# A change to a kernel

A Trainium2 kernel in raw Bass. Each change is traced through the code before it is run; then its result is given, and at the end why.

## The inputs

The reference program's inputs, by name, type and shape:

~~~text
L0_attn_x: float32 [2, 2048, 256]
L0_attn_ln_gamma: float32 [256]
L0_attn_ln_beta: float32 [256]
L0_attn_W_in: float32 [1024, 256]
L0_attn_conv_w: float32 [512, 1, 4]
L0_attn_conv_b: float32 [512]
L0_attn_W_out: float32 [256, 512]
L0_attn_A: float32 [16, 16]
L0_attn_Bm: float32 [16, 512]
L0_attn_Cm: float32 [16, 512]
L0_ffn_Wq: float32 [256, 512]
L0_ffn_bq: float32 [512]
L0_ffn_bn_gamma: float32 [64]
L0_ffn_bn_beta: float32 [64]
L0_ffn_sub_key0: float32 [32, 32]
L0_ffn_sub_key1: float32 [32, 32]
L0_ffn_expert_down: float32 [256, 256]
L0_ffn_expert_up: float32 [256, 256]
L1_attn_Wq: float32 [256, 256]
L1_attn_bq: float32 [256]
L1_attn_Wk: float32 [256, 256]
L1_attn_bk: float32 [256]
L1_attn_Wv: float32 [256, 256]
L1_attn_bv: float32 [256]
L1_attn_Wo: float32 [256, 256]
L1_attn_bo: float32 [256]
L1_ffn_gate_w: float32 [8, 256]
L1_ffn_gate_b: float32 [8]
L1_ffn_w1: float32 [8, 256, 1024]
L1_ffn_b1: float32 [8, 1024]
L1_ffn_w2: float32 [8, 1024, 256]
L1_ffn_b2: float32 [8, 256]
~~~

## The kernel

This version passes the check below. Parts that the changes do not touch are left out, as marked.

~~~python
from contextlib import ExitStack
import numpy as np
import concourse.bass as bass
from concourse import mybir
F32 = mybir.dt.float32
BF16 = mybir.dt.bfloat16
I32 = mybir.dt.int32
U32 = mybir.dt.uint32
ALU = mybir.AluOpType
ACT = mybir.ActivationFunctionType
AX_X = mybir.AxisListType.X
P = 128
BATCH, SEQ, D = 2, 2048, 256
# ... lines 14 to 18 left out
DC = D // P
# ... lines 20 to 37 left out
EXPERTS, FF, CAP = 8, 1024, 640
CT = CAP // P
FC = FF // P
SLOTS = EXPERTS * CAP
PARTS_Q = (0, 0, 1, 1, 0, 2)
PARTS_K = (0, 1, 0, 1, 2, 0)
def program(nc, inp, out):
    ctx = ExitStack()
    with ctx:
        def sem(name):
            return ctx.enter_context(nc.semaphore(name))
        def keep(name, shape, dt=F32):
            return ctx.enter_context(nc.sbuf_tensor(name, shape, dt))
        res = keep("res", [P, TILES, D])
        ident = keep("ident", [P, P])
# ... lines 53 to 63 left out
        with ExitStack() as c0:
            normT = c0.enter_context(nc.sbuf_tensor("normT", [P, DC, TOK], F32))
            with ExitStack() as c1:
                ssmT = c1.enter_context(nc.sbuf_tensor("ssmT", [P, DC, TOK], F32))
                norm_first(nc, sem, inp, res, normT, ssmT, ident, identb, weights)
                ssm(nc, sem, res, normT, ssmT, weights, keys, moe_in)
            product_keys(nc, sem, res, normT, ident, weights, keys)
# ... lines 71 to 73 left out
        with ExitStack() as c2:
            logits = c2.enter_context(nc.sbuf_tensor("logits", [P, TILES, EXPERTS], F32))
            places = Places(nc, sem, inp, c2)
            norm_project(nc, sem, inp, res, rows, ident, rowsT, v_pad, logits, places)
            operands = Operands(nc, sem, ahead, rowsT, v_pad)
            route(nc, sem, logits, weight, gather_at, scatter_at, places, operands, identb)
        with ExitStack() as c3:
            wo = c3.enter_context(nc.sbuf_tensor("wo", [P, DC, D], F32))
            attention(nc, sem, inp, res, operands, rows, scatter_at, moe_in, wo, ident, identb)
# ... lines 83 to 85 left out
            attention_out(nc, sem, res, ctxt, wo, ident, experts)
        moe(nc, sem, inp, res, weight, gather_at, moe_out, ident, out, experts)
# ... lines 88 to 97 left out
class Weights:
    def __init__(self, nc, sem, stack, inp):
        def sb(name, shape):
            return stack.enter_context(nc.sbuf_tensor("w_" + name, shape, F32, side="right"))
# ... lines 102 to 142 left out
def norm_first(nc, sem, inp, res, normT, ssmT, ident, identb, weights):
    x = inp["x"].rearrange("b (t p) d -> p (b t) d", p=P)
    with ExitStack() as c:
        def sb(name, shape, dt=F32):
            return c.enter_context(nc.sbuf_tensor("n1_" + name, shape, dt))
# ... lines 148 to 161 left out
        with nc.Block() as block:
            @block.sync
            def _(sp):
                for h in range(2):
                    sp.dma_start(res[:, h * SUB:(h + 1) * SUB, :], x[:, h * SUB:(h + 1) * SUB, :]).then_inc(x_in[h], 16)
                for t, src in ((ident, inp["c_ident"]), (gb, inp["gb"])):
                    sp.dma_start(t[:], src).then_inc(const_in, 16)
                with sp.Fori(1, BLOCKS // 2) as jj:
# ... lines 170 to 175 left out
            def _(pool):
                weights.clear(nc.gpsimd)
                with pool.Fori(0, BLOCKS // 2) as jj:
# ... lines 179 to 184 left out
            def _(dve):
# ... lines 186 to 189 left out
                def statistics(j, h, jj):
# ... lines 191 to 194 left out
                    if not isinstance(j, int) or j > 0:
# ... lines 196 to 223 left out
                def two_blocks(jj, final):
                    for h in range(2):
                        j = jj * 2 + h
                        if not (final and h):
# ... lines 228 to 230 left out
                with dve.Fori(0, BLOCKS // 2 - 1) as jj:
# ... lines 232 to 234 left out
            def _(pe):
# ... lines 236 to 238 left out
                with pe.Fori(0, BLOCKS // 2) as jj:
                    for h in range(2):
# ... lines 241 to 243 left out
                        for d in range(DC):
                            for s in range(SUB):
                                last = nc.tensor.transpose(ps[:, h, d, s * P:(s + 1) * P], xn[:, h, s, d * P:(d + 1) * P], ident[:])
# ... lines 247 to 249 left out
                        for d in range(DC):
                            for s in range(SUB):
                                last = nc.tensor.transpose(ps[:, h, DC + d, s * P:(s + 1) * P], x2[:, h, s, d * P:(d + 1) * P], ident[:])
                        last.then_inc(turned2, 1)
            @block.scalar
            def _(act):
                act.wait_ge(const_in, 32)
                nc.scalar.activation(identb[:], ident[:], ACT.Copy)
# ... lines 258 to 260 left out
                def two_blocks(jj, final):
                    for h in range(2):
                        j = jj * 2 + h
                        if not (final and h):
# ... lines 265 to 272 left out
                with act.Fori(0, BLOCKS // 2 - 1) as jj:
                    two_blocks(jj, False)
                two_blocks(BLOCKS // 2 - 1, True)
class KeyStats:
    def __init__(self, nc, sem, stack):
        def sb(name, shape):
            return stack.enter_context(nc.sbuf_tensor("ks_" + name, shape, F32, side="right"))
# ... lines 280 to 345 left out
def ssm(nc, sem, res, normT, ssmT, weights, keys, moe_in):
    w_in, w_ine, w_out, bmT = weights.w_in, weights.w_ine, weights.w_out, weights.bmT
    cm, own, cw, pw, inner = weights.cm, weights.own, weights.cw, weights.pw, weights.inner
    with ExitStack() as c:
        def sb(name, shape, dt=F32):
            return c.enter_context(nc.sbuf_tensor("ss_" + name, shape, dt))
# ... lines 352 to 468 left out
        c_made, c_left, o_made, o_left = sem("mx_c_made"), sem("mx_c_left"), sem("mx_o_made"), sem("mx_o_left")
        own_ok = sem("mx_own_ok")
        halo_ok, conv_ok, gate_ok, silu_ok, y_ok = (sem("mx_" + n) for n in ("halo_ok", "conv_ok", "gate_ok", "silu_ok", "y_ok"))
        with nc.Block() as block:
            @block.tensor
            def _(pe):
# ... lines 475 to 487 left out
                def finish(j, more):
# ... lines 489 to 495 left out
                    for s in range(SUB):
                        pe.wait_ge(o_left, j * SUB + s + 1)
# ... lines 498 to 502 left out
                with pe.Fori(0, BLOCKS - 1) as j:
# ... lines 504 to 506 left out
            def _(act):
# ... lines 508 to 524 left out
                with act.Fori(0, BLOCKS) as j:
                    enter(j)
            @block.vector
            def _(dve):
                dve.nop().then_inc(o_made, 1)
                dve.nop().then_inc(c_left, 2)
                dve.nop().then_inc(o_left, 2)
# ... lines 532 to 548 left out
                def finish(j, more):
# ... lines 550 to 560 left out
                    for s in range(SUB):
                        dve.wait_ge(o_made, j * SUB + s + 2)
                        row = res[:, bass.ds(j * SUB + s, 1), :].rearrange("p a n -> p (a n)")
                        nc.vector.tensor_tensor(row, row, pC[:, s % 2, 0:D], ALU.add).then_inc(o_left, 1)
# ... lines 565 to 567 left out
                with dve.Fori(0, BLOCKS - 1) as j:
                    finish(j, True)
                finish(BLOCKS - 1, False)
def product_keys(nc, sem, res, normT, ident, weights, stats):
# ... lines 572 to 574 left out
    with ExitStack() as c:
        def sb(name, shape, dt=F32):
            return c.enter_context(nc.sbuf_tensor("pk_" + name, shape, dt))
# ... lines 578 to 587 left out
        both = sb("both", [P, 2, PK_HEADS])
# ... lines 589 to 598 left out
        pT = c.enter_context(nc.psum_tensor("pk_pT", [P, BLK], F32))
        pO = c.enter_context(nc.psum_tensor("pk_pO", [P, BLK], F32))
        turned = pT[:].rearrange("p (e t) -> p e t", e=DC)
        names = ("relay", "piece", "piece_out", "sq_ok", "n2_ok", "root_ok", "inv_ok", "sc_ok", "s_ok", "ex_ok", "search",
                 "a0_ok", "multiplied", "prod_ok", "summed", "wt_ok", "turn_ok", "gw_ok", "o_ok", "o_left")
        (relay, piece, piece_out, sq_ok, n2_ok, root_ok, inv_ok, sc_ok, s_ok, ex_ok, search,
         a0_ok, multiplied, prod_ok, summed, wt_ok, turn_ok, gw_ok, o_ok, o_left) = (sem("pk_" + n) for n in names)
        def rounds(engine, step):
            with engine.Fori(0, PAIRS // 4 - 1) as jj:
# ... lines 608 to 611 left out
        with nc.Block() as block:
            @block.tensor
            def _(pe):
# ... lines 615 to 618 left out
                pe.nop().then_inc(o_left, 1)
# ... lines 620 to 644 left out
                def step(n, b, i, final):
                    if i % 2 and not final:
                        norms(b + 2 + i // 2)
                    if i % 2 == 0 and not final:
                        pieces(b + 2 + i // 2, range(QCH))
                    if not (final and i >= 1):
# ... lines 651 to 653 left out
                    for t in range(2):
                        for e in range(DC):
                            last = nc.tensor.transpose(turned[:, e, t * P:(t + 1) * P], wt[:, t, e * P:(e + 1) * P], ident[:])
                    last.then_inc(turn_ok, 1)
                    pe.wait_ge(gw_ok, n + 2)
                    pe.wait_ge(o_left, n + 1)
# ... lines 660 to 664 left out
                    if i % 2 == 0 and not final:
# ... lines 666 to 677 left out
            def _(act):
                def queries(b, h):
                    if not isinstance(b, int) or b > 1:
# ... lines 681 to 686 left out
                    if not isinstance(b, int) or b > 0:
                        act.wait_ge(n2_ok, b)
                    nc.scalar.activation(qs[:], qn[:, h], ACT.Square).then_inc(sq_ok, 1)
                def roots(b, h):
                    act.wait_ge(n2_ok, b + 1)
                    if not isinstance(b, int) or b > 1:
                        act.wait_ge(inv_ok, b * 2 - 2)
                    nc.scalar.activation(nrm[:, h, :], pN[:, 0:SUB * SETS], ACT.Sqrt).then_inc(root_ok, 1)
                def gates(b, h):
                    if not isinstance(b, int) or b > 1:
# ... lines 697 to 700 left out
                def exps(k, slot):
                    act.wait_ge(s_ok, k + 2)
                    if not isinstance(k, int) or k > 1:
                        act.wait_ge(prod_ok, k * 2 - 2)
                    nc.scalar.activation(ex[:, slot], s_[:, slot], ACT.Exp).then_inc(ex_ok, 1)
                def step(n, b, i, final):
                    if i % 2 == 0 and not final:
                        queries(b + 2 + i // 2, i // 2)
                    if not (final and i >= 2):
                        exps(n + 2, i % 2)
                    if i % 2 and not final:
# ... lines 712 to 723 left out
            def _(pool):
                with pool.Fori(0, PAIRS // 2) as kk:
# ... lines 726 to 739 left out
            def _(dve):
# ... lines 741 to 750 left out
                def scale(k, b, h, slot):
                    dve.wait_ge(sc_ok, k + 1)
                    dve.wait_ge(inv_ok, b * 2 + 2)
                    if not isinstance(k, int) or k > 1:
# ... lines 755 to 820 left out
                def leave(n, b, h, p):
# ... lines 822 to 824 left out
                    nc.vector.tensor_tensor(gw[:], g[:, h, :, p * 2 * P:(p + 1) * 2 * P], turned, ALU.mult).then_inc(gw_ok, 1)
                def onto_res(n):
                    dve.wait_ge(o_ok, n + 2)
                    rows = res[:, bass.ds(n * 2, 2), :]
                    nc.vector.tensor_tensor(rows, rows, pO[:].rearrange("p (t d) -> p t d", t=2), ALU.add).then_inc(o_left, 1)
                def step(n, b, i, final):
                    after = not (final and i == 3)
                    if after:
                        pair = Search(n + 1, (i + 1) % 2)
                        pair.best()
                    if not (final and i >= 2):
# ... lines 836 to 840 left out
                    if after:
                        pair.only_four()
                    add_heads(n, 0)
                    if after:
                        pair.mark()
                        pair.mask()
                    add_heads(n, 1)
                    add_last(n)
                    if after:
                        pair.sums()
                    leave(n, b + i // 2, i // 2, i % 2)
                    if after:
                        pair.shares()
                        pair.rest()
# ... lines 855 to 858 left out
                pair = Search(0, 0)
                pair.best()
                scale(1, 0, 0, 1)
                for stage in (pair.only_four, pair.mark, pair.mask, pair.sums, pair.shares, pair.rest):
                    stage()
                rounds(dve, step)
def norm_project(nc, sem, inp, res, rows, ident, rowsT, v_pad, logits, places):
    with ExitStack() as c:
        def sb(name, shape, dt=F32):
            return c.enter_context(nc.sbuf_tensor("pj_" + name, shape, dt))
# ... lines 869 to 873 left out
        xT = sb("xT", [P, 2, DC, BLK])
        w = [sb("w" + n, [P, DC, D]) for n in "qk"]
        wv = sb("wv", [P, DC, D + EXPERTS])
        b = [sb("b" + n, [P, 2]) for n in "qk"]
        bv = sb("bv", [P, D])
        gate_b = sb("gate_b", [P, EXPERTS])
        cos = sb("cos", [P, BATCH, SEQ])
        sin = sb("sin", [P, BATCH, SEQ])
        turn = sb("turn", [P, 4, BLK])
# ... lines 883 to 886 left out
        pT = c.enter_context(nc.psum_tensor("pj_pT", [P, DC, BLK], F32))
        pE = c.enter_context(nc.psum_tensor("pj_pE", [P, 4, BLK], F32))
        pV = c.enter_context(nc.psum_tensor("pj_pV", [P, 2, BLK], F32))
        (w_ok, stat, var_ok, std_ok, xn_ok, turned, kept, x_ok, p_ok, p_left, v_ok, v_left, rot, r_ok, part0, part1,
         part2, rest1, padded, store_free, relay) = (sem("pj_" + n) for n in (
             "w_ok", "stat", "var_ok", "std_ok", "xn_ok", "turned", "kept", "x_ok", "p_ok", "p_left", "v_ok", "v_left",
# ... lines 893 to 898 left out
        loads = [(w[0][:], inp["Wq"]), (w[1][:], inp["Wk"]), (wv[:, :, 0:D], inp["Wv"]), (wv[:, :, D:], inp["gate"]),
                 (b[0][:], inp["bq"]), (b[1][:], inp["bk"]), (bv[:], inp["bv"].broadcast_to((P, D))),
                 (gate_b[:], inp["gate_b"].broadcast_to((P, EXPERTS)))]
        assert BATCH == 2 and BLOCKS == 8
        W_ALL = 16 * len(loads)
        with nc.Block() as block:
            @block.sync
            def _(sp):
# ... lines 907 to 916 left out
                with sp.Fori(0, BATCH) as bt:
                    with sp.Fori(0, PB // 2) as ii:
# ... lines 919 to 937 left out
            def _(pool):
# ... lines 939 to 944 left out
                with pool.Fori(0, BLOCKS // 2) as jj:
# ... lines 946 to 954 left out
            def _(act):
# ... lines 956 to 964 left out
                def turn(n, h):
                    act.wait_ge(turned, n + 2)
                    if not isinstance(n, int) or n > 1:
                        act.wait_ge(v_ok, (n - 1) * SUB + 1)
                    nc.scalar.activation(xT[:, h], pT[:], ACT.Copy).then_inc(x_ok, 1)
# ... lines 970 to 975 left out
                def two_blocks(jj, final):
                    for h in range(2):
                        j = jj * 2 + h
                        more = not (final and h)
                        if more:
                            keep(j + 1)
                            turn(j + 1, 1 - h)
# ... lines 983 to 987 left out
                        if not final:
# ... lines 989 to 991 left out
                turn(0, 0)
                root(1)
                with act.Fori(0, BLOCKS // 2 - 1) as jj:
# ... lines 995 to 997 left out
            def _(pe):
                pe.nop().then_inc(x_ok, 1)
                def transposes(n):
                    pe.wait_ge(xn_ok, n * SUB + SUB)
                    pe.wait_ge(x_ok, n + 1)
                    for d in range(DC):
                        for s in range(SUB):
                            last = nc.tensor.transpose(pT[:, d, s * P:(s + 1) * P], xn[:, s, d * P:(d + 1) * P], ident[:])
                    last.then_inc(turned, 1)
                def two_blocks(jj, final):
                    for h in range(2):
                        j = jj * 2 + h
                        pe.wait_ge(x_ok, j + 2)
                        for qk in range(2):
                            pe.wait_ge(p_left, j * 2 + qk + 1)
                            for eo in range(2):
                                for d in range(DC):
                                    last = nc.tensor.matmul(pE[:, qk * 2 + eo, :], w[qk][:, d, eo * P:(eo + 1) * P], xT[:, h, d, :],
                                                            start=d == 0, stop=d == DC - 1)
                            last.then_inc(p_ok, 1)
                            if qk == 0 and not (final and h):
                                transposes(j + 1)
                        for s in range(SUB):
                            pe.wait_ge(v_left, (j * SUB + s) * 2 + 1)
                            for d in range(DC):
                                last = nc.tensor.matmul(pV[:, s % 2, 0:D + EXPERTS], xT[:, h, d, s * P:(s + 1) * P], wv[:, d, :],
# ... lines 1024 to 1027 left out
                with pe.Fori(0, BLOCKS // 2 - 1) as jj:
# ... lines 1029 to 1031 left out
            def _(dve):
                dve.nop().then_inc(turned, 1)
# ... lines 1034 to 1038 left out
                def variance(n):
                    if not isinstance(n, int) or n > 0:
# ... lines 1041 to 1050 left out
                def normalise(n):
# ... lines 1052 to 1054 left out
                    dve.wait_ge(turned, n + 1)
# ... lines 1056 to 1060 left out
                def rotate(j, qk):
# ... lines 1062 to 1065 left out
                    for k, (eo, table) in enumerate(((0, cos), (0, sin), (1, sin), (1, cos))):
                        nc.vector.scalar_tensor_tensor(turn[:, k, :], pE[:, qk * 2 + eo, :], b[qk][:, eo:eo + 1],
# ... lines 1068 to 1071 left out
                    nc.vector.tensor_tensor(r[:, qk], turn[:, 0:2, :], turn[:, 2:4, :], ALU.subtract).then_inc(r_ok, 1)
                def two_blocks(jj, final):
                    dve.wait_ge(tables, jj + 1)
                    for h in range(2):
                        j = jj * 2 + h
                        if not (final and h):
# ... lines 1078 to 1081 left out
                        for s in range(SUB):
# ... lines 1083 to 1086 left out
                            nc.vector.tensor_tensor(lg, pV[:, s % 2, D:D + EXPERTS], gate_b[:], ALU.add).then_inc(v_left, 1)
                        if not final:
# ... lines 1089 to 1094 left out
                with dve.Fori(0, BLOCKS // 2 - 1) as jj:
                    two_blocks(jj, False)
                two_blocks(BLOCKS // 2 - 1, True)
class Operands:
    def __init__(self, nc, sem, stack, rowsT, v_pad):
        def sb(name, shape, dt):
            return stack.enter_context(nc.sbuf_tensor("op_" + name, shape, dt, side="right"))
# ... lines 1102 to 1114 left out
class Places:
    def __init__(self, nc, sem, inp, stack):
        def sb(name, shape):
            return stack.enter_context(nc.sbuf_tensor("pl_" + name, shape, F32))
        self.inp = inp
        self.before = sb("before", [P, P])
        self.ones = sb("ones", [P, P])
        self.expert = sb("expert", [P, EXPERTS])
# ... lines 1123 to 1128 left out
def route(nc, sem, logits, weight, gather_at, scatter_at, places, operands, identb):
    TE = TILES * EXPERTS
    with ExitStack() as c:
        def sb(name, shape, dt=F32):
            return c.enter_context(nc.sbuf_tensor("rt_" + name, shape, dt))
        before, ones, expert, trash, w_ok = places.before, places.ones, places.expert, places.trash, places.ok
        e = sb("e", [P, TILES, EXPERTS])
        hot = sb("hot", [P, TILES, EXPERTS])
        cand = sb("cand", [P, TILES, EXPERTS])
        sums = sb("sums", [P, 2, TILES, EXPERTS])
        at = sb("at", [P, TILES, EXPERTS])
# ... lines 1140 to 1143 left out
        with nc.Block() as block:
# ... lines 1145 to 1165 left out
            def _(dve):
# ... lines 1167 to 1169 left out
                def by_token(k):
                    return v[:, k, :].unsqueeze(2).broadcast_to((P, TILES, EXPERTS))
                per_expert = expert[:].unsqueeze(1).broadcast_to((P, TILES, EXPERTS))
# ... lines 1173 to 1176 left out
                then(nc.vector.tensor_scalar(cand[:], hot[:], -float(EXPERTS), None, ALU.mult))
# ... lines 1178 to 1180 left out
                then(nc.vector.tensor_scalar(v[:, IDX, :], v[:, IDX, :], float(EXPERTS), None, ALU.add))
# ... lines 1182 to 1186 left out
                then(nc.vector.tensor_copy(sums[:, 0, 1:, :], pc[:, 1, 0:TE].rearrange("p (t e) -> p t e", e=EXPERTS)[:, :TILES - 1]))
# ... lines 1188 to 1192 left out
                then(nc.vector.tensor_tensor(at[:], sums[:, cur], pc[:, 0, 0:TE].rearrange("p (t e) -> p t e", e=EXPERTS), ALU.add))
# ... lines 1194 to 1210 left out
def attention_timeline():
# ... lines 1212 to 1214 left out
    ready, turn = [], None
    for s in range(2):
# ... lines 1217 to 1223 left out
        for n in mine:
# ... lines 1225 to 1230 left out
            for pair in range(2):
                events.append(("S", n + 1, pair))
# ... lines 1233 to 1238 left out
            if turn is not None:
                events.append(("T", turn))
                turn = None
            events.append(("V", n))
            if n + 1 == len(steps) or steps[n + 1][:2] != steps[n][:2]:
                turn = 4 * s + steps[n][1]
                events.append(("O", turn))
# ... lines 1246 to 1252 left out
    events.append(("T", turn))
# ... lines 1254 to 1256 left out
def attention(nc, sem, inp, res, operands, rows, scatter_at, moe_in, wo, ident, identb):
# ... lines 1258 to 1272 left out
    with ExitStack() as c:
        def sb(name, shape, dt=F32):
            return c.enter_context(nc.sbuf_tensor("at_" + name, shape, dt))
# ... lines 1276 to 1291 left out
        names = ("w_ok", "masks_ok", "m_made", "m_left", "neg_ok", "row_made", "row_ok", "row_in",
                 "s_made", "p_ok", "pv", "o_ok", "turned", "inv_ok", "ctx_ok", "relay", "clean", "sent")
        (w_ok, masks_ok, m_made, m_left, neg_ok, row_made, row_ok, row_in,
         s_made, p_ok, pv, o_ok, turned, inv_ok, ctx_ok, relay, clean, sent) = (sem("at_" + n) for n in names)
        g_in, G_IN = operands.g_in, operands.per_group
        with nc.Block() as block:
            @block.sync
            def _(sp):
# ... lines 1300 to 1303 left out
                with sp.Fori(1, ROUNDS) as rnd:
# ... lines 1305 to 1308 left out
            def _(pool):
# ... lines 1310 to 1320 left out
                with pool.Fori(0, ROUNDS - 1) as rnd:
# ... lines 1322 to 1330 left out
            def _(pe):
# ... lines 1332 to 1358 left out
                def scores(rnd, step, pair):
                    s, qt, kt = STEPS[step % len(STEPS)]
                    n = rnd * len(STEPS) + step
                    if kt == 0 and pair == 0:
# ... lines 1363 to 1366 left out
                    pe.wait_ge(p_ok, n * 2 + pair + 1)
                    for x in range(2):
                        h = pair * 2 + x
                        last = nc.tensor.matmul(pS[:, pair, x, r * P:], k[0:ROWS, s, h, kt * P:(kt + 1) * P],
                                                q[0:ROWS, s, h, qt * BLK + r * P:(qt + 1) * BLK], start=True, stop=not diag)
                        if diag:
                            last = nc.tensor.matmul(pS[:, pair, x, r * P:(r + 1) * P], identb[:], mask_q, start=False, stop=True)
# ... lines 1374 to 1386 left out
                def turn_out(n, rows):
# ... lines 1388 to 1390 left out
                    for qs in range(SUB):
                        last = nc.tensor.transpose(pR[:, qs * P:(qs + 1) * P], o[:, qs * P:(qs + 1) * P], ident[:])
                    last.then_inc(turned, 1)
# ... lines 1394 to 1398 left out
                for pair in range(2):
                    scores(0, 0, pair)
                def one_round(rnd, final):
                    first = rnd * ITEMS
                    rows, turns, slot1 = AHEAD, 0, False
                    for e in EVENTS:
                        if final and last_round(e):
# ... lines 1406 to 1422 left out
                with pe.Fori(0, ROUNDS - 1) as rnd:
# ... lines 1424 to 1426 left out
            def _(act):
# ... lines 1428 to 1431 left out
                def exps(rnd, step, pair):
# ... lines 1433 to 1435 left out
                    act.wait_ge(s_made, n * 2 + pair + 1)
                    if pair == 0:
                        act.wait_ge(pv, n + 1)
                    nc.scalar.activation(prob[:, step % RING, pair * 2:pair * 2 + 2, r * P:], pS[:, pair, :, r * P:],
                                         ACT.Exp, scale=HD ** -0.5).then_inc(p_ok, 1)
                def row_copy(n):
                    act.wait_ge(row_made, n + 1)
                    if not isinstance(n, int) or n > 0:
# ... lines 1444 to 1447 left out
                for pair in range(2):
                    exps(0, 0, pair)
                def one_round(rnd, final):
                    for e in EVENTS:
                        if final and last_round(e):
# ... lines 1453 to 1457 left out
                        elif e[0] == "O":
# ... lines 1459 to 1461 left out
                            act.wait_ge(turned, n + 1)
                            nc.scalar.activation(o[:], pO[:], ACT.Copy).then_inc(o_ok, 1)
                with act.Fori(0, ROUNDS - 1) as rnd:
# ... lines 1465 to 1467 left out
            def _(dve):
                nc.vector.memset(pR[:], 0.0).then_inc(clean, 1)
                dve.nop().then_inc(neg_ok, 1)
                dve.nop().then_inc(turned, 1)
# ... lines 1472 to 1479 left out
                def negate(rnd, it):
                    dve.wait_ge(m_left, unit_number(rnd, it, UNITS[it % QT] - 1) + 3)
                    if not isinstance(rnd, int) or rnd > 0 or it > 1:
                        dve.wait_ge(row_made, rnd * ITEMS + it - 1)
                    nc.vector.tensor_reduce(neg[:, it % 2], peak[:, :, :, 0:it % QT + 1], AX_X, ALU.max, negate=True).then_inc(neg_ok, 1)
                def outputs(rnd, it):
                    n, s, qt = rnd * ITEMS + it, it // QT, it % QT
                    dve.wait_ge(turned, n + 2)
# ... lines 1488 to 1499 left out
                def one_round(rnd, final):
                    for e in EVENTS:
                        if final and last_round(e):
# ... lines 1503 to 1509 left out
                with dve.Fori(0, ROUNDS - 1) as rnd:
                    one_round(rnd, False)
                one_round(ROUNDS - 1, True)
class Experts:
    def __init__(self, nc, sem, inp, stack, moe_in):
        def sb(name, shape):
            return stack.enter_context(nc.sbuf_tensor("ex_" + name, shape, F32, side="right"))
        self.inp, self.moe_in = inp, moe_in
        self.w1 = [sb(f"w1_{s}", [P, DC, FF]) for s in range(2)]
        self.w2 = [sb(f"w2_{s}", [P, FC, D]) for s in range(2)]
        self.xe = [sb(f"xe_{s}", [P, CT, D]) for s in range(2)]
        self.b1 = sb("b1", [P, EXPERTS, FC])
        self.b2 = sb("b2", [P, EXPERTS, D])
        self.e_in = [sem(f"ex_e_in{s}") for s in range(2)]
        self.b_ok = sem("ex_b_ok")
    def load_biases(self, sp):
        sp.dma_start(self.b1[:], self.inp["b1"]).then_inc(self.b_ok, 16)
        sp.dma_start(self.b2[:].rearrange("p e d -> p (e d)"), self.inp["b2"].broadcast_to((P, EXPERTS * D))).then_inc(self.b_ok, 16)
    def load(self, sp, e, s):
        rows = self.moe_in[bass.ds(e * CAP, CAP), :].rearrange("(t p) d -> p t d", p=P)
        sp.dma_start(self.xe[s][:], rows).then_inc(self.e_in[s], 16)
        for w, name in ((self.w1, "w1"), (self.w2, "w2")):
            sp.dma_start(w[s][:], self.inp[name][:, bass.ds(e, 1), :, :].rearrange("p a c f -> p (a c) f")).then_inc(self.e_in[s], 16)
def attention_out(nc, sem, res, ctxt, wo, ident, experts):
    with ExitStack() as c:
        cx = [c.enter_context(nc.sbuf_tensor(f"ao_cx{h}", [P, SUB, D], F32)) for h in range(2)]
        cT = [c.enter_context(nc.sbuf_tensor(f"ao_cT{h}", [P, DC, BLK], F32)) for h in range(2)]
        pC = c.enter_context(nc.psum_tensor("ao_pC", [P, 2, DC, BLK], F32))
        pW = c.enter_context(nc.psum_tensor("ao_pW", [P, 2, BLK], F32))
        got, turned, cT_ok, made, left = (sem("ao_" + n) for n in ("got", "turned", "cT_ok", "made", "left"))
        with nc.Block() as block:
            @block.sync
            def _(sp):
                experts.load_biases(sp)
                for s in range(2):
                    experts.load(sp, s, s)
            @block.gpsimd
            def _(pool):
                pool.nop().then_inc(turned, 2)
                with pool.Fori(0, BATCH) as b:
                    with pool.Fori(0, QT // 2) as ii:
                        for h in range(2):
                            i = ii * 2 + h
                            pool.wait_ge(turned, b * QT + i + 1)
                            nc.gpsimd.tensor_copy(cx[h][:].rearrange("p s (g c) -> p g s c", g=HG),
                                                  ctxt[:, bass.ds(b * HG, HG), bass.ds(i * SUB, SUB), :]).then_inc(got, 1)
            @block.tensor
            def _(pe):
                pe.nop().then_inc(cT_ok, 2)
                def turn(j, h):
                    pe.wait_ge(got, j + 1)
                    pe.wait_ge(cT_ok, j + 1)
                    for d in range(DC):
                        for s in range(SUB):
                            last = nc.tensor.transpose(pC[:, h, d, s * P:(s + 1) * P], cx[h][:, s, d * P:(d + 1) * P], ident[:])
                    last.then_inc(turned, 1)
                def two_blocks(jj, final):
                    for h in range(2):
                        j = jj * 2 + h
                        if not (final and h):
                            turn(j + 1, 1 - h)
                        pe.wait_ge(cT_ok, j + 3)
                        for s in range(SUB):
                            pe.wait_ge(left, j * SUB + s + 1)
                            for d in range(DC):
                                last = nc.tensor.matmul(pW[:, s % 2, 0:D], cT[h][:, d, s * P:(s + 1) * P], wo[:, d, :],
                                                        start=d == 0, stop=d == DC - 1)
                            last.then_inc(made, 1)
                turn(0, 0)
                with pe.Fori(0, BLOCKS // 2 - 1) as jj:
                    two_blocks(jj, False)
                two_blocks(BLOCKS // 2 - 1, True)
            @block.scalar
            def _(act):
                act.nop().then_inc(made, SUB + 1)
                with act.Fori(0, BLOCKS // 2) as jj:
                    for h in range(2):
                        j = jj * 2 + h
                        act.wait_ge(turned, j + 3)
                        act.wait_ge(made, j * SUB + 1)
                        nc.scalar.activation(cT[h][:], pC[:, h], ACT.Copy).then_inc(cT_ok, 1)
            @block.vector
            def _(dve):
                dve.nop().then_inc(left, 2)
                with dve.Fori(0, BLOCKS) as j:
                    for s in range(SUB):
                        dve.wait_ge(made, j * SUB + s + SUB + 2)
                        row = res[:, bass.ds(j * SUB + s, 1), :].rearrange("p a n -> p (a n)")
                        nc.vector.tensor_tensor(row, row, pW[:, s % 2, 0:D], ALU.add).then_inc(left, 1)
def moe(nc, sem, inp, res, weight, gather_at, moe_out, ident, out, experts):
    HC = CT * P // 2
    with ExitStack() as c:
        def sb(name, shape, dt=F32):
            return c.enter_context(nc.sbuf_tensor("me_" + name, shape, dt))
# ... lines 1604 to 1610 stand in the diff
        pX = c.enter_context(nc.psum_tensor("me_pX", [P, 2, BLK], F32))
        pH = c.enter_context(nc.psum_tensor("me_pH", [P, 4, BLK], F32))
        pO = c.enter_context(nc.psum_tensor("me_pO", [P, 2, BLK], F32))
        stored, b1_ok, relay = sem("me_rows_stored"), sem("me_b1_ok"), sem("me_relay")
        e_out = [sem(f"me_e_out{s}") for s in range(2)]
        x_turn, x_left, h_made, h_left, o_made, o_left = (
            sem("me_" + n) for n in ("x_turn", "x_left", "h_made", "h_left", "o_made", "o_left"))
        with nc.Block() as block:
            @block.sync
            def _(sp):
                sp.nop().then_inc(o_made, 1)
                with sp.Fori(1, EXPERTS // 2) as pair:
                    for s in range(2):
                        sp.wait_ge(o_made, (pair * 2 + s - 1) * CT + 1)
# ... lines 1625 to 1639 stand in the diff
                                n = f * 2 + k
# ... lines 1641 to 1648 stand in the diff
                            for f in range(FC):
# ... lines 1650 to 1655 stand in the diff
                act.wait_ge(b_ok, 32)
                with act.Fori(0, EXPERTS) as e:
                    act.wait_ge(o_made, e * CT + 1)
                    act.wait_ge(h_left, e * FC * 2 + 4)
                    act.nop().then_inc(relay, 1)
                    nc.scalar.activation(b1e[:], b1[:, bass.ds(e, 1), :].rearrange("p a b -> p (a b)"), ACT.Copy).then_inc(b1_ok, 1)
                    act.wait_ge(b1_ok, e + 1)
                    for n in range(FC * 2):
                        act.wait_ge(h_made, e * FC * 2 + n + 2)
                        nc.scalar.activation(h[:, n // 2, (n % 2) * HC:(n % 2 + 1) * HC], pH[:, n % 4, 0:HC], ACT.Relu,
                                             bias=b1e[:, n // 2:n // 2 + 1]).then_inc(h_left, 1)
            @block.vector
            def _(dve):
                dve.nop().then_inc(h_made, 1)
                dve.nop().then_inc(stored, 2)
# ... lines 1671 to 1689 stand in the diff
                    for s in range(2):
                        e = pair * 2 + s
                        pool.wait_ge(o_left, (e + 1) * CT + 2)
                        pool.dma_start(moe_out[bass.ds(e * CAP, CAP), :].rearrange("(t p) d -> p t d", p=P), eo[s][:]).then_inc(e_out[s], 16)
                        pool.wait_ge(e_out[s], (pair + 1) * 16)
                        pool.nop().then_inc(stored, 1)
        got = [sem(f"me_got{j}") for j in range(BLOCKS)]
        done, stored = sem("me_done"), sem("me_stored")
        rows_out = out.rearrange("b (t p) d -> p (b t) d", p=P)
        y2 = [y[:, :, s, :] for s in range(2)]
        with nc.Block() as block:
            @block.gpsimd
            def _(pool):
                for j in range(BLOCKS):
                    if j >= 2:
                        pool.wait_ge(done, (j - 1) * SUB)
                    for t in range(SUB):
                        at = j * SUB + t
                        pool.indirect_dma_start(y2[j % 2][:, t, :], None, moe_out,
                                                bass.IndirectOffsetOnAxis(ap=gather_at[:, at:at + 1], axis=0)).then_inc(got[j], 16)
            @block.vector
            def _(dve):
                for j in range(BLOCKS):
                    dve.wait_ge(got[j], 16 * SUB)
                    for t in range(SUB):
                        at = j * SUB + t
                        nc.vector.scalar_tensor_tensor(res[:, at, :], y2[j % 2][:, t, :], weight[:, at:at + 1], res[:, at, :],
                                                       ALU.mult, ALU.add).then_inc(done, 1)
            @block.sync
            def _(sp):
                for j in range(BLOCKS):
                    sp.wait_ge(done, (j + 1) * SUB)
                    sp.dma_start(rows_out[:, j * SUB:(j + 1) * SUB, :], res[:, j * SUB:(j + 1) * SUB, :]).then_inc(stored, 16)
                sp.wait_ge(stored, 16 * BLOCKS)
def rows_on_partitions(w, chunks):
    return w.reshape(chunks, P, -1).transpose(1, 0, 2)
def arrays_for(i):
    a = {"x": i["L0_attn_x"]}
    ar = np.arange(P)
    a["c_ident"] = np.eye(P, dtype=np.float32)
    a["gb"] = np.stack([i["L0_attn_ln_gamma"].reshape(DC, P).T, i["L0_attn_ln_beta"].reshape(DC, P).T], 1)
    w_in = i["L0_attn_W_in"]
    a["W_inT"] = rows_on_partitions(w_in.T, DC)
    a["W_inE"] = rows_on_partitions(w_in[:INNER], IC)
    a["W_outT"] = rows_on_partitions(i["L0_attn_W_out"].T, IC)
    a["A"], a["A_T"] = i["L0_attn_A"], i["L0_attn_A"].T
    a["BmT"] = rows_on_partitions(i["L0_attn_Bm"].T, IC)
    a["Cm"] = i["L0_attn_Cm"]
    a["c_own"] = (ar[:, None] // STATE == np.arange(GROUPS)[None]).astype(np.float32)
    starts = np.arange(BLOCKS + 1) % (SEQ // BLK) == 0
    a["c_inner"] = np.tile(1.0 - starts.astype(np.float32), (P, 1))
    a["conv"] = rows_on_partitions(np.concatenate([i["L0_attn_conv_w"][:, 0], i["L0_attn_conv_b"][:, None]], 1), IC)
    a["Wq0"] = rows_on_partitions(i["L0_ffn_Wq"], DC)
    chan = np.stack([np.tile(i["L0_ffn_" + n], 2) for n in ("bn_gamma", "bn_beta")], 1)
    a["pk_vec"] = np.concatenate([i["L0_ffn_bq"].reshape(QCH, P).T, chan], 1)
    a["key0T"], a["key1T"] = i["L0_ffn_sub_key0"].T, i["L0_ffn_sub_key1"].T
    a["downT"] = rows_on_partitions(i["L0_ffn_expert_down"].T, DC)
    a["up"] = rows_on_partitions(i["L0_ffn_expert_up"], DC)
    a["c_heads"] = (ar[:, None] % QD == ar[None] % QD).astype(np.float32) / PK_HEADS
    a["c_halves"] = (ar[:, None] // HALF == np.arange(P // HALF)[None]).astype(np.float32)
    even_odd = np.concatenate([np.arange(0, D, 2), np.arange(1, D, 2)])
    for n in "qk":
        a["W" + n] = rows_on_partitions(i["L1_attn_W" + n][:, even_odd], DC)
        a["b" + n] = i["L1_attn_b" + n][even_odd].reshape(2, P).T
    a["Wv"], a["Wo"] = (rows_on_partitions(i["L1_attn_W" + n], DC) for n in "vo")
    a["bv"], a["bo"] = i["L1_attn_bv"][None], i["L1_attn_bo"][None]
    freq = np.power(10000.0, -2.0 * np.arange(P) / D).astype(np.float32)
    angle = (freq[:, None] * np.arange(SEQ, dtype=np.float32)[None]).astype(np.float64)
    a["c_cos"], a["c_sin"] = np.cos(angle).astype(np.float32), np.sin(angle).astype(np.float32)
    later = np.where(ar[None] > ar[:, None], -1e30, 0.0).astype(np.float32)
    a["c_masks"] = np.stack([later, later.T], 1)
    a["gate"] = rows_on_partitions(i["L1_ffn_gate_w"].T, DC)
    a["gate_b"] = i["L1_ffn_gate_b"][None]
    a["w1"] = i["L1_ffn_w1"].reshape(EXPERTS, DC, P, FF).transpose(2, 0, 1, 3)
    a["b1"] = i["L1_ffn_b1"].reshape(EXPERTS, FC, P).transpose(2, 0, 1)
    a["w2"] = i["L1_ffn_w2"].reshape(EXPERTS, FC, P, D).transpose(2, 0, 1, 3)
    a["b2"] = i["L1_ffn_b2"].reshape(1, EXPERTS * D)
    a["c_before"] = (ar[:, None] <= ar[None]).astype(np.float32)
    a["c_ones"] = np.ones((P, P), np.float32)
    a["c_trash"] = (SLOTS + ar[:, None] + P * np.arange(TILES)[None]).astype(np.float32)
    a["c_expert"] = np.tile(np.arange(EXPERTS, dtype=np.float32), (P, 1))
# ... lines 1771 to 1782 left out
~~~

## The check

Each version is built for the chip and then run in the instruction-level simulator with its race detector on. The run must end, and the outputs must be finite and agree with the reference within bounds. A version can fail by a data race, a semaphore race, a deadlock, NaN or inf, wrong values, a read of memory that it has not written, or a refusal by the build. The simulator fills memory that was never written with NaN and refuses most reads of bytes that still belong to an earlier tile. The race detector takes semaphore waits and drains, with what follows from them, as order. Queue order serves between TensorE's matmuls and transposes, except in the row-tile case below; on another engine it does not order a compute instruction's write after an earlier compute instruction's read, whatever the distance. It also counts as data races, when nothing orders them, two engines on one PSUM bank and 32-partition quadrant, reads included; two matmuls from different row tiles of one tiling mode into one bank and quadrant; and two Pool instructions in which different Q7 cores both read or both write the same 16 partitions, the cores being counted from each operand's start partition. A wait on an engine's compute instruction covers its earlier compute instructions. Most reads of SBUF or PSUM bytes last written under another tensor's name are refused, padding included.

## Change 1, to the kernel above

~~~diff
--- before.py
+++ after.py
@@ -1604,7 +1604,7 @@
         w1, w2, xe, b1, b2 = experts.w1, experts.w2, experts.xe, experts.b1, experts.b2
         b_ok, e_in = experts.b_ok, experts.e_in
         b1e = sb("b1e", [P, FC])
-        xT = sb("xT", [P, DC, CT * P])
+        xT = [sb(f"xT_{s}", [P, DC, CT * P]) for s in range(2)]
         h = sb("h", [P, FC, CT * P])
         eo = [sb(f"eo_{s}", [P, CT, D]) for s in range(2)]
         y = sb("y", [P, SUB, 2, D])
@@ -1625,15 +1625,16 @@
                         experts.load(sp, pair * 2 + s, s)
             @block.tensor
             def _(pe):
-                with pe.Fori(0, EXPERTS // 2) as pair:
+                def turn(e, s, pair):
+                    pe.wait_ge(e_in[s], pair * 48 + 48)
+                    for t in range(CT):
+                        pe.wait_ge(x_left, e * CT + t + 1)
+                        for d in range(DC):
+                            last = nc.tensor.transpose(pX[:, t % 2, d * P:(d + 1) * P], xe[s][:, t, d * P:(d + 1) * P], ident[:])
+                        last.then_inc(x_turn, 1)
+                def two_experts(pair, final):
                     for s in range(2):
                         e = pair * 2 + s
-                        pe.wait_ge(e_in[s], pair * 48 + 48)
-                        for t in range(CT):
-                            pe.wait_ge(x_left, e * CT + t + 1)
-                            for d in range(DC):
-                                last = nc.tensor.transpose(pX[:, t % 2, d * P:(d + 1) * P], xe[s][:, t, d * P:(d + 1) * P], ident[:])
-                            last.then_inc(x_turn, 1)
                         pe.wait_ge(x_left, e * CT + CT + 2)
                         for f in range(FC):
                             for k in range(2):
@@ -1641,8 +1642,10 @@
                                 pe.wait_ge(h_left, e * FC * 2 + n + 1)
                                 for d in range(DC):
                                     last = nc.tensor.matmul(pH[:, n % 4, 0:HC], w1[s][:, d, f * P:(f + 1) * P],
-                                                            xT[:, d, k * HC:(k + 1) * HC], start=d == 0, stop=d == DC - 1)
+                                                            xT[s][:, d, k * HC:(k + 1) * HC], start=d == 0, stop=d == DC - 1)
                                 last.then_inc(h_made, 1)
+                        if not (final and s):
+                            turn(e + 1, 1 - s, pair + s)
                         pe.wait_ge(h_left, (e + 1) * FC * 2 + 4)
                         for t in range(CT):
                             pe.wait_ge(o_left, e * CT + t + 1)
@@ -1650,6 +1653,10 @@
                                 last = nc.tensor.matmul(pO[:, t % 2, 0:D], h[:, f, t * P:(t + 1) * P], w2[s][:, f, :],
                                                         start=f == 0, stop=f == FC - 1)
                             last.then_inc(o_made, 1)
+                turn(0, 0, 0)
+                with pe.Fori(0, EXPERTS // 2 - 1) as pair:
+                    two_experts(pair, False)
+                two_experts(EXPERTS // 2 - 1, True)
             @block.scalar
             def _(act):
                 act.nop().then_inc(h_left, 4)
@@ -1671,19 +1678,27 @@
                 dve.nop().then_inc(x_left, 2)
                 dve.nop().then_inc(o_left, 2)
                 dve.wait_ge(b_ok, 32)
-                with dve.Fori(0, EXPERTS // 2) as pair:
+                def turned(e, s):
+                    if not isinstance(e, int) or e > 1:
+                        dve.wait_ge(h_made, (e - 1) * FC * 2 + 1)
+                    for t in range(CT):
+                        dve.wait_ge(x_turn, e * CT + t + 1)
+                        nc.vector.tensor_copy(xT[s][:, :, t * P:(t + 1) * P],
+                                              pX[:, t % 2, 0:D].rearrange("p (c n) -> p c n", c=DC)).then_inc(x_left, 1)
+                def two_experts(pair, final):
                     for s in range(2):
                         e = pair * 2 + s
-                        dve.wait_ge(h_made, e * FC * 2 + 1)
-                        for t in range(CT):
-                            dve.wait_ge(x_turn, e * CT + t + 1)
-                            nc.vector.tensor_copy(xT[:, :, t * P:(t + 1) * P],
-                                                  pX[:, t % 2, 0:D].rearrange("p (c n) -> p c n", c=DC)).then_inc(x_left, 1)
+                        if not (final and s):
+                            turned(e + 1, 1 - s)
                         dve.wait_ge(stored, e + 1)
                         for t in range(CT):
                             dve.wait_ge(o_made, e * CT + t + 2)
                             nc.vector.tensor_tensor(eo[s][:, t, :], pO[:, t % 2, 0:D],
                                                     b2[:, bass.ds(e, 1), :].rearrange("p a d -> p (a d)"), ALU.add).then_inc(o_left, 1)
+                turned(0, 0)
+                with dve.Fori(0, EXPERTS // 2 - 1) as pair:
+                    two_experts(pair, False)
+                two_experts(EXPERTS // 2 - 1, True)
             @block.gpsimd
             def _(pool):
                 with pool.Fori(0, EXPERTS // 2) as pair:
~~~

### Trace

1. The hunks in order.
 - Buffers: `xT` [P, 2, 640] becomes a list `xT[0]`, `xT[1]`, 5120 bytes per partition each.
 - PE: the transposes move into `turn(e, s, pair)` (`e_in`, `x_left`, `x_turn`, pX). They are called for e = 0 up front, and for e + 1 between the up-projection and the down-projection of e. The last expert makes no call.
 - PE: the up-projection reads `xT[s]`.
 - PE: the loop is peeled, with pairs 0 to 2 in the Fori and pair 3 static.
 - DVE: the copies move into `turned(e, s)`. Their wait becomes `h_made >= (e - 1) * 16 + 1`, for e > 1 or symbolic e. They are called for e + 1 before the `pO` additions of e. The peeling is the same.

2. Space and operands. FC = 8, CT = 5, HC = 320. Growth is 5 KiB. Among the visible residents, res 32768, w1 16384, w2 16384, xe 10240, b2 8192, xT 10240, h 20480, eo 10240 and y 8192 bytes make about 130 KiB, below the roughly 208 KiB usable. The copies cover columns 0 to 639 for both d before the up-projection reads them, under the name `xT_0` or `xT_1`. Engines and memories of the operands are unchanged. This closes.

3. Arrival of `xe`, `w1` and `w2`. `turn(e + 1, 1 - s, pair + s)` waits `e_in[1 - s] >= (pair + s) * 48 + 48`. For e = 0 it turns expert 1, slot 1, at 48. For e = 1 it turns expert 2, slot 0, at 96. For e = 6 it turns expert 7, slot 1, pair 3, at 192. Each is the full count of three DMAs per load. SP reloads a slot for expert e after `o_made >= (e - 1) * 5 + 1`, when the down-projection of e - 2 has ended. The transposes of e - 2 are earlier still. This closes.

4. Can `xT[s]` be overwritten while being read? `turned(e)` waits `h_made >= (e - 1) * 16 + 1`. With the initial 1, that means 16(e - 1) groups, so the up-projections through e - 2, the last reader of that slot, are done. For e = 2 it is 17, for e = 7 it is 97. For e = 1 the symbolic wait is 1, and nothing has read `xT[1]`. That wait of 1 is met by DVE's own nop. PE's first `h_made` increment comes after `x_left >= 7`, which covers DVE's earlier nop, so the increments are ordered. Reads of the new copy follow `x_left >= 5e + 7`, which is 2 plus all 5(e + 1) copies. This closes.

5. pX banks. For expert e, t uses bank t % 2. Since CT is odd, t = 4 of e and t = 0 of e + 1 both use bank 0. The wait in `turn(e + 1)` at t = 0 is `x_left >= 5e + 6`, only 5e + 4 copies, so it misses copy (e, 4). However, PE passed `x_left >= 5e + 7` before the up-projection of e, and that covers it. At t = 2 the wait is `5e + 8`, which is copy (e + 1, 0), the previous reader of bank 0. This closes.

6. Deadlock. PE runs: turn 0, up 0, turn 1, down 0, up 1, turn 2, down 1, and so on. DVE runs: copy 0, copy 1, add 0, copy 2, add 1, and so on. Turn e + 1 needs copies of e + 1 at t = 2. DVE reaches them after add e - 1, which needs down e - 1, already issued. Add e needs `stored >= e + 1`, that is e - 1 stores, of experts 0 to e - 2, and these depend only on add e - 2. The load of e + 1 needs down e - 1. ACT writes h for e after `o_made >= 5e + 1`, so after down e - 1. No cycle appears.

7. pO banks. Here CT is odd too: (e - 1, 4) and (e, 0) share `pO[:, 0]`. The down-projection waits `o_left >= e * CT + t + 1`. At t = 0 that is 5e + 1. Less the initial 2, it gives 5e - 1 additions, indices 0 to 5e - 2. Addition index 5e - 1, which is (e - 1, 4), is not counted. What else orders that DVE read before PE's new write of bank 0?

8. In the version before, DVE did add e - 1 and then copy e, and PE waited `x_left >= 5e + 7` before the matmuls of e. The last copy of e came after add (e - 1, 4), so that wait covered it. Now copy e stands before add e - 1 on DVE, so the same wait no longer covers the addition.

9. Middle trip, e = 3. Before down 3, PE runs turn 4, whose t = 2 wait is `x_left >= 23`. That is 21 copies, hence copy (4, 0). On DVE copy 4 follows add 2, including (2, 4). So down 3 at t = 0 is ordered through that wait. The same holds for e = 1 to 6. For e = 0 there is no earlier reader.

10. Last trip, e = 7, final and s = 1: `if not (final and s)` skips both `turn` and `turned`. PE runs down 6, then `x_left >= 42` (copies of 7, which precede add 6 on DVE), up 7 with `h_left` waits, `h_left >= 132`, and then `o_left >= 36`. That is 34 additions, indices 0 to 33. Index 34 is (6, 4): it reads `pO[:, 0, 0:D]` after `o_made >= 36`. PE's matmul for (7, 0) writes that very region.

11. Is there an indirect order? The `h_left` increments come from ACT. ACT waits on `b_ok`, `o_made`, `h_left`, `b1_ok` and `h_made`. Of these only DVE's first nop on `h_made` comes from DVE. The ACT wait `o_made >= 36` shows PE's group is complete, not that DVE has read it. The Pool stores and `stored` reach DVE, not PE. PE's last `e_in` wait was in turn 7, before down 6, and it rests on SP's `o_made`. Nothing links add (6, 4) to PE before the write of (7, 0). The next wait, 37 at t = 1, would cover it, but it comes after that write.

12. The long up-projection of expert 7 makes it likely in time that the addition has already finished, so values may well be right. Timing is not order, though: the threshold of 36 is met without index 34. The Trainium skill's page on PSUM says two engines touching one bank and quadrant at once collide, and that the hardware does not arbitrate. It asks for a semaphore guard by bank and quadrant. That guard is missing for this pair.

13. Remaining places: `eo[s]` for e waits `stored >= e + 1`, which covers the store of e - 2. pH, at `h_left >= 16e + n + 1`, still covers relu n - 4. The second block is unchanged. These close.

14. Weighing: the only fault found is in the static tail. The matmul of (7, 0) into `pO[:, 0]` is unordered against DVE's addition (6, 4), because the reordering of DVE removed cover that the last expert does not regain from `turn`. It is a missing edge on every schedule. The forecast is a data race on PSUM. The remaining doubt is whether the detector credits an `o_left` value already above 36.

Verdict before the run: it fails with a data race (chance of passing: 8 in 100).

### Result

The version failed with a data race.

~~~text
PsumBankConflict: PSUM bank conflict (core 0): PE WRITE(me_pO) and the earlier DVE READ(me_pO) both use PSUM bank 6, partitions 0-31, and nothing orders them: the earlier instruction is DVE instruction #3649 and engine PE is only synchronized with DVE instructions through #3648.
Prior Instruction I-15514 : DVE TensorTensor wait:S[me_o_made]>=36 out=[dt.float32@me_eo_0_set+1024:[[1280, 128], [1, 256]]] in=[dt.float32@me_pO_set:[[1024, 128], [1, 256]], dt.float32@ex_b2_set+1536:[[2048, 128], [1, 256]]] op=AluOpType.add  update:S[me_o_left]++1
Current Instruction I-15219 :  PE Matmult wait:S[me_o_left]>=36 out=[dt.float32@me_pO_set:[[1024, 128], [1, 256]]] in=[dt.float32@ex_w2_1_set:[[2048, 128], [1, 256]], dt.float32@me_h_set:[[5120, 128], [1, 128]]] start_tensor_calc=True stop_tensor_calc=False tile_size=(128, 128) tile_position=(0, 0) 
~~~

## Trying a fix

Steps 7 to 11 found this fault. PE I-15219 waits `me_o_left` >= 36, which stops at DVE #3648; DVE #3649 (I-15514), addition (6, 4), still reads `pO[:, 0]`. At t = 0 the wait has to be 5e + 2, which counts all 5e earlier additions.

~~~diff
--- before.py
+++ after.py
@@ -1649,5 +1649,5 @@
                         pe.wait_ge(h_left, (e + 1) * FC * 2 + 4)
                         for t in range(CT):
-                            pe.wait_ge(o_left, e * CT + t + 1)
+                            pe.wait_ge(o_left, e * CT + max(t, 1) + 1)
                             for f in range(FC):
                                 last = nc.tensor.matmul(pO[:, t % 2, 0:D], h[:, f, t * P:(t + 1) * P], w2[s][:, f, :],
~~~

At t = 0 the wait becomes 5e + 2, so 37 for expert 7, which includes addition (6, 4). At t = 1 it stays 5e + 2, and later t keep their thresholds. Expert 0 is met by the initial 2. Deadlock is the new risk, but additions of e - 1 need only copies of e, down-projection e - 1 and stores through e - 3, all issued without down-projection e. A second, hidden fault remains possible but looks unlikely. Chance of passing: 92 in 100.

The patched version passed the check.

The run confirms the missing edge: with 37 at t = 0 the check passes, though the patched version was not run on a chip. The patch cures the fault and keeps the second `xT`, the early turn and the peeled tail. For e = 1 to 6, `turn(e + 1)` already gave this order, so the order added is the one expert 7 lacked.

## Why change 1 failed

The deciding rule, from the check and the Trainium skill's PSUM page, is that two engines on one bank and quadrant need an order, since the hardware does not arbitrate. Before the change the `x_left` wait gave it, as DVE added e - 1 before copying e. A chip lacks that order too. Expert 7's up-projection stands between, so an actual collision looks unlikely (not run).

The trace in hindsight. Steps 7 to 11 decided it, and they hold. The doubt in step 14, whether the detector credits an `o_left` already above 36, is settled: it does not. Steps 7 to 11 rest on printed lines alone.

To carry over. When software pipelining moves one engine's copies ahead of its older reads, recheck every bank whose own wait falls short and was covered by a wait on another semaphore, and do so separately for the peeled last trip. An odd tile count over two banks makes the last tile of one item share a bank with the first tile of the next, where the bank index restarts with each item.
